# A change to a kernel

A Trainium2 kernel in Tile for eight cores. Each change is traced through the code before it is run; then its result is given, and at the end why.

## The inputs

From the reference program:

~~~python
kernel_name = 'mk_adj_ffn_d1_adj_r2_beff75'
_drawn_inputs = setup_float32
def setup_float32(seed: int=0):
    np.random.seed(seed)
    _w = jnp.asarray
    def _rec_inputs():
        import jax
        import jax.numpy as jnp
        _gk = jax.random.key(0)
        x = -0.0002928 + 1 * jax.random.normal(jax.random.fold_in(_gk, 1), (4096, 256), jnp.float32)
        _a = jax.random.bernoulli(jax.random.fold_in(_gk, 2), 0.000488281, (4096, 4096))
        _a = jnp.logical_or(_a, jnp.swapaxes(_a, -1, -2))
        _a = jnp.logical_or(_a, jnp.eye(4096, dtype=bool))
        _af = _a.astype(jnp.float32)
        _af = _af * jax.random.uniform(jax.random.fold_in(_gk, 3), (4096, 4096), jnp.float32, 0.05, 5.41998)
        adj = _af
        return (x, adj)
    x, adj = _rec_inputs()
    def _L0_gnn_setup():
        import jax, jax.numpy as jnp
        import numpy as np
        N = 4096
        D = 256
        EPS = 1e-12
        key = jax.random.key(0)
        k1, k2 = jax.random.split(key)
        cur = jax.random.normal(k1, (N, D), dtype=jnp.float32)
        incidence_m = jax.random.normal(k2, (N, N), dtype=jnp.float32)
        return {'cur': cur, 'incidence_m': incidence_m}
    _L0_gnn_all = _L0_gnn_setup()
    _L0_gnn_in = {k: v for k, v in _L0_gnn_all.items() if k in ()}
    del _L0_gnn_all
    def _L0_ffn_setup():
        import jax, jax.numpy as jnp
        import numpy as np
        MAX_THRESHOLD = 0.25
        B, S, D, E = (8, 2048, 256, 8)
        key = jax.random.key(0)
        ks = jax.random.split(key, 5)
        scale = 1.0 / np.sqrt(D)
        return {'inputs': jax.random.normal(ks[0], (B, S, D), dtype=jnp.float32), 'W_gate': jax.random.normal(ks[1], (D, E), dtype=jnp.float32) * scale, 'b_gate': jnp.zeros((E,), dtype=jnp.float32), 'W_thr': jax.random.normal(ks[2], (D, 1), dtype=jnp.float32) * scale, 'b_thr': jnp.zeros((1,), dtype=jnp.float32), 'W_exp': jax.random.normal(ks[3], (E, D, D), dtype=jnp.float32) * scale, 'b_exp': jnp.zeros((E, D), dtype=jnp.float32)}
    _L0_ffn_all = _L0_ffn_setup()
    _L0_ffn_in = {k: v for k, v in _L0_ffn_all.items() if k in ('W_gate', 'b_gate', 'W_thr', 'b_thr', 'W_exp', 'b_exp')}
    del _L0_ffn_all
    return {'x': x, 'adj': adj, 'L0_ffn_W_gate': _L0_ffn_in['W_gate'], 'L0_ffn_b_gate': _L0_ffn_in['b_gate'], 'L0_ffn_W_thr': _L0_ffn_in['W_thr'], 'L0_ffn_b_thr': _L0_ffn_in['b_thr'], 'L0_ffn_W_exp': _L0_ffn_in['W_exp'], 'L0_ffn_b_exp': _L0_ffn_in['b_exp']}
def setup_float32(seed=0):
    import zlib
    import numpy as np
    out = dict(_drawn_inputs(seed))
    spreads = {'L0_ffn_b_gate': (0.0, 0.1), 'L0_ffn_b_exp': (0.0, 0.1)}
    factors = {}
    for name, (base, spread) in spreads.items():
        noise = np.random.default_rng([zlib.crc32(name.encode()), seed]).standard_normal(out[name].shape)
        drawn = base * np.exp(spread * noise) if base else spread * noise
        out[name] = jnp.asarray(drawn.astype(out[name].dtype))
    for name, factor in factors.items():
        out[name] = (out[name] * factor).astype(out[name].dtype)
    return out
def setup_inputs():
    return {k: jnp.asarray(v).astype(jnp.bfloat16) for k, v in setup_float32(0).items()}
~~~

## The kernel

This version passes the check below.

~~~python
from concourse import bass, mybir
from concourse.masks import make_identity
BF = mybir.dt.bfloat16
F32 = mybir.dt.float32
A = mybir.AluOpType
AF = mybir.ActivationFunctionType
AX = mybir.AxisListType
ET = mybir.EngineType
GROUP = [list(range(8))]
P, N, D, E = 128, 4096, 256, 8
T = 4
NB = N // P
YW = 258
H = N // 2
def input_shard_spec():
    rows = (("core_a", "core_b", "hbm"), None)
    return {"x": rows, "adj": rows}
class Net:
    def __init__(self, tc, ins, outs, pools):
        self.tc, self.nc, self.ins, self.out = tc, tc.nc, ins, outs[0]
        self.cp, self.ap, self.mp, self.tp, self.wp, self.pp, self.pa, self.pm = pools
        self.adjs, self.mks, self.hs, self.ats, self.accs = {}, {}, {}, {}, {}
        self.x1s, self.zs, self.zts, self.exs, self.gs, self.us, self.rws, self.oms = {}, {}, {}, {}, {}, {}, {}, {}
    def alloc_adj(self):
        self.adjs = {k: [self.ap.tile([P, H], BF, name=f"adj{k}_{h}") for h in range(2)] for k in range(T)}
    def load_adj(self, k, h):
        self.nc.sync.dma_start(out=self.adjs[k][h][:], in_=self.ins["adj"][k * P:(k + 1) * P, h * H:(h + 1) * H])
    def load_weights(self, eng):
        cp, ins = self.cp, self.ins
        self.wg = cp.tile([P, 2, E + 1], BF, name="wg")
        eng.dma_start(out=self.wg[:, :, 0:E], in_=ins["L0_ffn_W_gate"].rearrange("(k p) e -> p k e", p=P))
        eng.dma_start(out=self.wg[:, :, E:E + 1], in_=ins["L0_ffn_W_thr"].rearrange("(k p) e -> p k e", p=P))
        self.bg = cp.tile([1, E + 1], BF, name="bg")
        eng.dma_start(out=self.bg[:, 0:E], in_=ins["L0_ffn_b_gate"].rearrange("(o e) -> o e", o=1))
        eng.dma_start(out=self.bg[:, E:E + 1], in_=ins["L0_ffn_b_thr"].rearrange("(o e) -> o e", o=1))
        self.be = cp.tile([1, E * D], BF, name="be")
        eng.dma_start(out=self.be[:], in_=ins["L0_ffn_b_exp"].rearrange("(o e) f -> o (e f)", o=1))
        self.wx = cp.tile([P, 2, E, D], BF, name="wx")
        for k in range(2):
            eng.dma_start(out=self.wx[:, k], in_=ins["L0_ffn_W_exp"][:, k * P:(k + 1) * P, :].rearrange("e p f -> p e f"))
    def consts(self):
        nc, cp = self.nc, self.cp
        self.ident = cp.tile([P, P], BF, name="ident")
        make_identity(nc, self.ident[:])
        self.ones = cp.tile([1, P], BF, name="ones")
        nc.vector.memset(self.ones[:], 1.0)
        self.mhalf = cp.tile([P, 2], F32, name="mhalf")
        nc.vector.memset(self.mhalf[:], -0.5)
        self.warm = cp.tile([P, 1], F32, name="warm")
        nc.vector.memset(self.warm[:], 0.0)
        nc.scalar.activation(self.warm[:], self.warm[:], AF.Exp)
        self.ym = cp.tile([P, T, YW], BF, name="ym")
        nc.vector.memset(self.ym[:, :, D:YW], 1.0)
    def norm_x(self, xs):
        nc, cp = self.nc, self.cp
        self.xs = xs
        st = cp.tile([P, T, 6], F32, name="st")
        mv = cp.tile([P, T, 2], F32, name="mv")
        rs = [cp.tile([P, 2], F32, name=f"rs{i}") for i in range(2)]
        for i in range(2):
            for t in (2 * i, 2 * i + 1):
                nc.vector.bn_stats(st[:, t], xs[:, t])
                nc.vector.bn_aggr(mv[:, t], st[:, t])
            ve = cp.tile([P, 2], F32, name=f"ve{i}")
            nc.vector.tensor_scalar(ve[:], mv[:, 2 * i:2 * i + 2, 1], 1e-5, None, A.add)
            nc.gpsimd.tensor_tensor(rs[i][:], ve[:], self.mhalf[:], A.pow)
        for t in range(T):
            nc.vector.tensor_scalar(self.ym[:, t, 0:D], xs[:, t], mv[:, t, 0:1], rs[t // 2][:, t % 2:t % 2 + 1], A.subtract, A.mult)
    def count(self, k):
        nc, wp = self.nc, self.wp
        cs = wp.tile([P, 2], F32, name="cs")
        mk = []
        for h in range(2):
            m = self.mp.tile([P, H], BF, name=f"mk{h}")
            nc.vector.tensor_scalar(m[:], self.adjs[k][h][:], 0.0, 0.0, A.is_gt, A.add, accum_out=cs[:, h:h + 1])
            mk.append(m)
        cc = wp.tile([P, 1], F32, name="cc")
        nc.gpsimd.tensor_scalar(cc[:], cs[:, 0:1], cs[:, 1:2], 1e-24, A.add, A.max)
        hh = wp.tile([P, 1], F32, name="hh")
        nc.gpsimd.tensor_tensor(hh[:], cc[:], self.mhalf[:, 0:1], A.pow)
        self.mks[k], self.hs[k] = mk, hh
    def diag(self, k):
        dg = self.wp.tile([P, P], BF, name="dg")
        self.nc.vector.tensor_scalar(dg[:], self.ident[:], self.hs[k][:], None, A.mult)
        self.hs[k] = dg
    def inc(self, k, h):
        nc = self.nc
        m, a = self.mks[k][h], self.adjs[k][h]
        nc.vector.tensor_scalar(m[:], a[:], 0.0, self.hs[k][:], A.is_gt, A.mult)
        nc.vector.tensor_tensor(a[:], a[:], m[:], A.add)
    def flip_add(self, k, gs):
        nc = self.nc
        at = self.ats.setdefault(k, {})
        for g in gs:
            pt = self.pp.tile([P, 4, P], F32, name="pt", tag="pp")
            for j in range(4):
                b = g * 4 + j
                c = slice((b % 16) * P, (b % 16 + 1) * P)
                nc.tensor.matmul(pt[:, j], lhsT=self.adjs[k][b // 16][:, c], rhs=self.ident[:], start=True, stop=False)
                nc.tensor.matmul(pt[:, j], lhsT=self.mks[k][b // 16][:, c], rhs=self.hs[k][:], start=False, stop=True)
            o = self.tp.tile([P, 4, P], BF, name=f"at{g}")
            nc.scalar.copy(o[:], pt[:])
            at[g] = o
    def flip(self, k, qs):
        nc = self.nc
        at = self.ats.setdefault(k, {})
        for q in qs:
            pt = self.pp.tile([P, 8, P], BF, name="ptb", tag="pp")
            for j in range(8):
                b = q * 8 + j
                c = slice((b % 16) * P, (b % 16 + 1) * P)
                nc.tensor.transpose(pt[:, j], self.adjs[k][b // 16][:, c], self.ident[:])
            for s in range(2):
                o = self.tp.tile([P, 4, P], BF, name=f"at{2 * q + s}")
                at[2 * q + s] = o
                nc.scalar.copy(o[:], pt[:, 4 * s:4 * s + 4])
    def main(self, k, bs):
        nc = self.nc
        if 0 in bs:
            self.accs[k] = self.pa.tile([P, D + 1], F32, name="acc")
        acc = self.accs[k]
        for b in bs:
            nc.tensor.matmul(acc[:], lhsT=self.ats[k][b // 4][:, b % 4], rhs=self.ya[:, b // T, b % T, 0:D + 1], start=b == 0, stop=b == NB - 1)
    def resid(self, k):
        nc, wp = self.nc, self.wp
        acc = self.accs[k]
        rd = wp.tile([P, 1], F32, name="rd")
        nc.vector.reciprocal(rd[:], acc[:, D:D + 1])
        x1 = wp.tile([P, D], F32, name="x1")
        nc.vector.scalar_tensor_tensor(x1[:], acc[:, 0:D], rd[:], self.xs[:, k], A.mult, A.add)
        s2 = wp.tile([P, 6], F32, name="s2")
        m2 = wp.tile([P, 2], F32, name="m2")
        r2 = wp.tile([P, 1], F32, name="r2")
        nc.vector.bn_stats(s2[:], x1[:])
        nc.vector.bn_aggr(m2[:], s2[:])
        v2 = wp.tile([P, 1], F32, name="v2")
        nc.vector.tensor_scalar(v2[:], m2[:, 1:2], 1e-5, None, A.add)
        nc.gpsimd.tensor_tensor(r2[:], v2[:], self.mhalf[:, 0:1], A.pow)
        z = wp.tile([P, D], BF, name="z")
        nc.vector.tensor_scalar(z[:], x1[:], m2[:, 0:1], r2[:], A.subtract, A.mult)
        self.x1s[k], self.zs[k] = x1, z
    def zflip(self, k):
        nc = self.nc
        pz = self.pm.tile([P, 2, P], BF, name="pz", tag="pm")
        for c in range(2):
            nc.tensor.transpose(pz[:, c], self.zs[k][:, c * P:(c + 1) * P], self.ident[:])
        zt = self.wp.tile([P, 2, P], BF, name="zt")
        nc.scalar.copy(zt[:], pz[:])
        self.zts[k] = zt
    def gate(self, k):
        nc = self.nc
        zt = self.zts[k]
        pg = self.pm.tile([P, E + 1], F32, name="pg", tag="pm")
        nc.tensor.matmul(pg[:], lhsT=self.ones[:], rhs=self.bg[:], start=True, stop=False)
        for c in range(2):
            nc.tensor.matmul(pg[:], lhsT=zt[:, c], rhs=self.wg[:, c], start=False, stop=c == 1)
        self.gs[k] = pg
    def experts(self, k, qs):
        nc = self.nc
        zt = self.zts[k]
        ex = self.exs.setdefault(k, {})
        for q in qs:
            o = self.pp.tile([P, 2, D], F32, name="ex", tag="pp")
            of = o[:].rearrange("p e f -> p (e f)")
            nc.tensor.matmul(of, lhsT=self.ones[:], rhs=self.be[:, q * 512:(q + 1) * 512], start=True, stop=False)
            for c in range(2):
                nc.tensor.matmul(of, lhsT=zt[:, c], rhs=self.wx[:, c, 2 * q:2 * q + 2].rearrange("p e f -> p (e f)"), start=False, stop=c == 1)
            ex[q] = o
    def softmax(self, k):
        nc, wp = self.nc, self.wp
        pg = self.gs[k]
        nm = wp.tile([P, 1], F32, name="nm")
        nc.vector.tensor_reduce(nm[:], pg[:, 0:E], axis=AX.X, op=A.max, negate=True)
        th = wp.tile([P, 1], F32, name="th")
        nc.scalar.activation(th[:], pg[:, E:E + 1], AF.Tanh, scale=0.5)
        ep = wp.tile([P, E], F32, name="ep")
        sm = wp.tile([P, 1], F32, name="sm")
        nc.scalar.activation(ep[:], pg[:, 0:E], AF.Exp, bias=nm[:], accum_out=sm[:])
        t2 = wp.tile([P, 1], F32, name="t2")
        nc.vector.tensor_scalar(t2[:], th[:], 1.0, 0.125, A.add, A.mult)
        t3 = wp.tile([P, 1], F32, name="t3")
        nc.vector.tensor_scalar(t3[:], t2[:], sm[:], None, A.mult)
        u = wp.tile([P, E], F32, name="u")
        nc.vector.tensor_scalar(u[:], ep[:], t3[:], 0.0, A.subtract, A.max)
        ws = wp.tile([P, 1], F32, name="ws")
        nc.vector.reduce_sum(ws[:], u[:], axis=AX.X)
        w1 = wp.tile([P, 1], F32, name="w1")
        nc.vector.scalar_tensor_tensor(w1[:], ws[:], 0.0, ws[:], A.is_equal, A.add)
        rw = wp.tile([P, 1], F32, name="rw")
        nc.vector.reciprocal(rw[:], w1[:])
        un = wp.tile([P, E], F32, name="un")
        nc.vector.tensor_scalar(un[:], u[:], rw[:], None, A.mult)
        self.us[k] = un
    def combine(self, k):
        nc, wp = self.nc, self.wp
        om = wp.tile([P, D], BF, name="om")
        prev = self.x1s[k]
        for e in range(E):
            nx = om if e == E - 1 else wp.tile([P, D], F32, name="cmb")
            nc.vector.scalar_tensor_tensor(nx[:], self.exs[k][e // 2][:, e % 2], self.us[k][:, e:e + 1], prev[:], A.mult, A.add)
            prev = nx
        self.oms[k] = om
def kernel(tc, ins, outs):
    nc = tc.nc
    pool = lambda n, b, **kw: tc.tile_pool(name=n, bufs=b, **kw)
    PS = dict(space=bass.MemoryType.PSUM)
    with (
        pool("const", 1) as cp, pool("adjp", 1) as ap, pool("mkp", 2) as mp, pool("tp", 2) as tp, pool("work", 3) as wp,
        pool("pp", 5, **PS) as pp, pool("pa", 2, **PS) as pa, pool("pm", 1, **PS) as pm,
        nc.allow_non_contiguous_dma(reason="small weights"),
        tc.manual_schedule(),
    ):
        n = Net(tc, ins, outs, (cp, ap, mp, tp, wp, pp, pa, pm))
        xs = cp.tile([P, T, D], BF, name="xs")
        n.ya = ya = cp.tile([P, 8, T, YW], BF, name="ya")
        oa = [cp.tile([P, 8, D], BF, name=f"oa{k}") for k in range(T)]
        nc.sync.dma_start(out=xs[:], in_=ins["x"][:, :].rearrange("(t p) d -> p t d", p=P))
        with tc.collective(replica_groups=GROUP, shared_outs=[ya[:]], sems=1) as cc:
            n.alloc_adj()
            n.load_adj(0, 0)
            n.load_adj(0, 1)
            n.load_adj(1, 0)
            n.consts()
            n.norm_x(xs)
            inc = cc.remote_dma_broadcast_einops(ya[:].rearrange("p r t w -> p r (t w)"), n.ym[:].rearrange("p t w -> p (t w)"), remote_sem=cc.sems[0], repeat="R p f -> S p R f")
            cc.wait_inc(cc.sems[0], inc, acquire=[ya[:]])
        nc.vector.memset(n.adjs[1][1][:, 0:1], 0.0)
        n.load_adj(1, 1)
        n.load_adj(2, 0)
        n.load_adj(2, 1)
        n.load_weights(nc.sync)
        n.load_adj(3, 0)
        n.load_adj(3, 1)
        allb = range(NB)
        n.count(0)
        n.diag(0)
        n.flip_add(0, range(8))
        n.count(1)
        n.diag(1)
        n.flip_add(1, range(8))
        n.count(2)
        n.inc(2, 0)
        n.inc(2, 1)
        n.main(0, allb)
        n.resid(0)
        n.flip(2, range(4))
        n.zflip(0)
        n.gate(0)
        n.count(3)
        n.softmax(0)
        n.main(1, allb)
        n.experts(0, range(4))
        with tc.collective(replica_groups=GROUP, shared_outs=[o[:] for o in oa], sems=T) as co:
            def send(k):
                i = co.remote_dma_broadcast_einops(oa[k][:], n.oms[k][:], remote_sem=co.sems[k], repeat="R p f -> S p R f")
                co.wait_inc(co.sems[k], i, acquire=[oa[k][:]])
                nc.sync.dma_start(out=outs[0][:, :].rearrange("(r t p) d -> t p r d", t=T, p=P)[k], in_=oa[k][:])
            n.combine(0)
            send(0)
            n.resid(1)
            n.inc(3, 0)
            n.inc(3, 1)
            n.zflip(1)
            n.gate(1)
            n.main(2, range(0, 16))
            n.softmax(1)
            n.flip(3, range(4))
            n.main(2, range(16, 32))
            n.experts(1, range(4))
            n.combine(1)
            send(1)
            n.resid(2)
            n.main(3, range(0, 16))
            n.zflip(2)
            n.gate(2)
            n.softmax(2)
            n.main(3, range(16, 32))
            n.resid(3)
            n.experts(2, range(4))
            n.combine(2)
            send(2)
            n.zflip(3)
            n.gate(3)
            n.experts(3, range(4))
            n.softmax(3)
            n.combine(3)
            send(3)
~~~

## The check

Each version is built for the chip and then run in the instruction-level simulator with its race detector on. The run must end, and the outputs must be finite and agree with the reference within bounds. A version can fail by a data race, a semaphore race, a deadlock, NaN or inf, wrong values, a read of memory that it has not written, or a refusal by the build. The simulator fills memory that was never written with NaN and refuses most reads of bytes that still belong to an earlier tile. Tile gives a tile its slot at its first write; tiles of one tag take their slots in the order in which the code first writes them, while other ready work may be reordered; a deadlock over slots is found when the kernel is built. The race detector takes semaphore waits and drains, with what follows from them, as order. Queue order serves between TensorE's matmuls and transposes, except in the row-tile case below; on another engine it does not order a compute instruction's write after an earlier compute instruction's read, whatever the distance. It also counts as data races, when nothing orders them, two engines on one PSUM bank and 32-partition quadrant, reads included; two matmuls from different row tiles of one tiling mode into one bank and quadrant; and two Pool instructions in which different Q7 cores both read or both write the same 16 partitions, the cores being counted from each operand's start partition. A wait on an engine's compute instruction covers its earlier compute instructions. Most reads of SBUF or PSUM bytes last written under another tensor's name are refused, padding included.

## Change 1, to the kernel above

~~~diff
--- before.py
+++ after.py
@@ -12,15 +12,17 @@
 NB = N // P
 YW = 258
 H = N // 2
+SPLIT = 4
 def input_shard_spec():
     rows = (("core_a", "core_b", "hbm"), None)
     return {"x": rows, "adj": rows}
 class Net:
     def __init__(self, tc, ins, outs, pools):
         self.tc, self.nc, self.ins, self.out = tc, tc.nc, ins, outs[0]
-        self.cp, self.ap, self.mp, self.tp, self.wp, self.pp, self.pa, self.pm = pools
+        self.cp, self.ap, self.mp, self.tp, self.wp, self.pp, self.pa = pools
         self.adjs, self.mks, self.hs, self.ats, self.accs = {}, {}, {}, {}, {}
         self.x1s, self.zs, self.zts, self.exs, self.gs, self.us, self.rws, self.oms = {}, {}, {}, {}, {}, {}, {}, {}
+        self.prs, self.prevs = {}, {}
     def alloc_adj(self):
         self.adjs = {k: [self.ap.tile([P, H], BF, name=f"adj{k}_{h}") for h in range(2)] for k in range(T)}
     def load_adj(self, k, h):
@@ -33,8 +35,8 @@
         self.bg = cp.tile([1, E + 1], BF, name="bg")
         eng.dma_start(out=self.bg[:, 0:E], in_=ins["L0_ffn_b_gate"].rearrange("(o e) -> o e", o=1))
         eng.dma_start(out=self.bg[:, E:E + 1], in_=ins["L0_ffn_b_thr"].rearrange("(o e) -> o e", o=1))
-        self.be = cp.tile([1, E * D], BF, name="be")
-        eng.dma_start(out=self.be[:], in_=ins["L0_ffn_b_exp"].rearrange("(o e) f -> o (e f)", o=1))
+        self.be = cp.tile([E, D], BF, name="be")
+        eng.dma_start(out=self.be[:], in_=ins["L0_ffn_b_exp"][:, :])
         self.wx = cp.tile([P, 2, E, D], BF, name="wx")
         for k in range(2):
             eng.dma_start(out=self.wx[:, k], in_=ins["L0_ffn_W_exp"][:, k * P:(k + 1) * P, :].rearrange("e p f -> p e f"))
@@ -141,7 +143,7 @@
         self.x1s[k], self.zs[k] = x1, z
     def zflip(self, k):
         nc = self.nc
-        pz = self.pm.tile([P, 2, P], BF, name="pz", tag="pm")
+        pz = self.pp.tile([P, 2, P], BF, name="pz", tag="pp")
         for c in range(2):
             nc.tensor.transpose(pz[:, c], self.zs[k][:, c * P:(c + 1) * P], self.ident[:])
         zt = self.wp.tile([P, 2, P], BF, name="zt")
@@ -150,7 +152,7 @@
     def gate(self, k):
         nc = self.nc
         zt = self.zts[k]
-        pg = self.pm.tile([P, E + 1], F32, name="pg", tag="pm")
+        pg = self.pp.tile([P, E + 1], F32, name="pg", tag="pp")
         nc.tensor.matmul(pg[:], lhsT=self.ones[:], rhs=self.bg[:], start=True, stop=False)
         for c in range(2):
             nc.tensor.matmul(pg[:], lhsT=zt[:, c], rhs=self.wg[:, c], start=False, stop=c == 1)
@@ -162,9 +164,8 @@
         for q in qs:
             o = self.pp.tile([P, 2, D], F32, name="ex", tag="pp")
             of = o[:].rearrange("p e f -> p (e f)")
-            nc.tensor.matmul(of, lhsT=self.ones[:], rhs=self.be[:, q * 512:(q + 1) * 512], start=True, stop=False)
             for c in range(2):
-                nc.tensor.matmul(of, lhsT=zt[:, c], rhs=self.wx[:, c, 2 * q:2 * q + 2].rearrange("p e f -> p (e f)"), start=False, stop=c == 1)
+                nc.tensor.matmul(of, lhsT=zt[:, c], rhs=self.wx[:, c, 2 * q:2 * q + 2].rearrange("p e f -> p (e f)"), start=c == 0, stop=c == 1)
             ex[q] = o
     def softmax(self, k):
         nc, wp = self.nc, self.wp
@@ -191,14 +192,36 @@
         un = wp.tile([P, E], F32, name="un")
         nc.vector.tensor_scalar(un[:], u[:], rw[:], None, A.mult)
         self.us[k] = un
-    def combine(self, k):
-        nc, wp = self.nc, self.wp
-        om = wp.tile([P, D], BF, name="om")
+    def products(self, k):
+        nc, wp = self.nc, self.wp
+        un, ex = self.us[k], self.exs[k]
+        ub = wp.tile([P, E], BF, name="ub")
+        nc.vector.tensor_copy(ub[:], un[:])
+        pu = self.pp.tile([E, P], BF, name="pu", tag="pp")
+        nc.tensor.transpose(pu[:], ub[:], self.ident[:])
+        ut = wp.tile([E, P], BF, name="ut")
+        nc.scalar.copy(ut[:], pu[:])
+        pr = wp.tile([P, E - SPLIT, D], BF, name="pr")
+        for e in range(SPLIT, E):
+            nc.scalar.activation(pr[:, e - SPLIT], ex[e // 2][:, e % 2], AF.Copy, scale=un[:, e:e + 1])
+        self.prs[k] = pr, ut
+    def chain(self, k):
+        nc, wp = self.nc, self.wp
         prev = self.x1s[k]
-        for e in range(E):
-            nx = om if e == E - 1 else wp.tile([P, D], F32, name="cmb")
+        for e in range(SPLIT):
+            nx = wp.tile([P, D], F32, name="cmb")
             nc.vector.scalar_tensor_tensor(nx[:], self.exs[k][e // 2][:, e % 2], self.us[k][:, e:e + 1], prev[:], A.mult, A.add)
             prev = nx
+        self.prevs[k] = prev
+    def total(self, k):
+        nc, wp = self.nc, self.wp
+        pr, ut = self.prs[k]
+        ps = self.pp.tile([P, D], F32, name="ps", tag="pp")
+        nc.tensor.matmul(ps[:], lhsT=ut[:], rhs=self.be[:], start=True, stop=False)
+        for e in range(E - SPLIT):
+            nc.tensor.matmul(ps[:], lhsT=self.ident[:], rhs=pr[:, e], start=False, stop=e == E - SPLIT - 1)
+        om = wp.tile([P, D], BF, name="om")
+        nc.vector.tensor_tensor(om[:], ps[:], self.prevs[k][:], A.add)
         self.oms[k] = om
 def kernel(tc, ins, outs):
     nc = tc.nc
@@ -206,11 +229,11 @@
     PS = dict(space=bass.MemoryType.PSUM)
     with (
         pool("const", 1) as cp, pool("adjp", 1) as ap, pool("mkp", 2) as mp, pool("tp", 2) as tp, pool("work", 3) as wp,
-        pool("pp", 5, **PS) as pp, pool("pa", 2, **PS) as pa, pool("pm", 1, **PS) as pm,
+        pool("pp", 6, **PS) as pp, pool("pa", 2, **PS) as pa,
         nc.allow_non_contiguous_dma(reason="small weights"),
         tc.manual_schedule(),
     ):
-        n = Net(tc, ins, outs, (cp, ap, mp, tp, wp, pp, pa, pm))
+        n = Net(tc, ins, outs, (cp, ap, mp, tp, wp, pp, pa))
         xs = cp.tile([P, T, D], BF, name="xs")
         n.ya = ya = cp.tile([P, 8, T, YW], BF, name="ya")
         oa = [cp.tile([P, 8, D], BF, name=f"oa{k}") for k in range(T)]
@@ -220,12 +243,12 @@
             n.load_adj(0, 0)
             n.load_adj(0, 1)
             n.load_adj(1, 0)
+            n.load_adj(1, 1)
             n.consts()
             n.norm_x(xs)
             inc = cc.remote_dma_broadcast_einops(ya[:].rearrange("p r t w -> p r (t w)"), n.ym[:].rearrange("p t w -> p (t w)"), remote_sem=cc.sems[0], repeat="R p f -> S p R f")
             cc.wait_inc(cc.sems[0], inc, acquire=[ya[:]])
-        nc.vector.memset(n.adjs[1][1][:, 0:1], 0.0)
-        n.load_adj(1, 1)
+        nc.vector.memset(n.adjs[2][0][:, 0:1], 0.0)
         n.load_adj(2, 0)
         n.load_adj(2, 1)
         n.load_weights(nc.sync)
@@ -238,50 +261,59 @@
         n.count(1)
         n.diag(1)
         n.flip_add(1, range(8))
+        n.main(0, allb)
         n.count(2)
         n.inc(2, 0)
         n.inc(2, 1)
-        n.main(0, allb)
         n.resid(0)
-        n.flip(2, range(4))
+        n.main(1, range(0, 16))
         n.zflip(0)
         n.gate(0)
+        n.main(1, range(16, 32))
+        n.softmax(0)
+        n.flip(2, range(4))
+        n.experts(0, range(4))
         n.count(3)
-        n.softmax(0)
-        n.main(1, allb)
-        n.experts(0, range(4))
+        n.resid(1)
+        n.products(0)
+        n.chain(0)
+        n.main(2, range(0, 16))
+        n.total(0)
+        n.zflip(1)
+        n.gate(1)
+        n.inc(3, 0)
+        n.inc(3, 1)
+        n.main(2, range(16, 32))
+        n.softmax(1)
         with tc.collective(replica_groups=GROUP, shared_outs=[o[:] for o in oa], sems=T) as co:
             def send(k):
                 i = co.remote_dma_broadcast_einops(oa[k][:], n.oms[k][:], remote_sem=co.sems[k], repeat="R p f -> S p R f")
                 co.wait_inc(co.sems[k], i, acquire=[oa[k][:]])
                 nc.sync.dma_start(out=outs[0][:, :].rearrange("(r t p) d -> t p r d", t=T, p=P)[k], in_=oa[k][:])
-            n.combine(0)
             send(0)
-            n.resid(1)
-            n.inc(3, 0)
-            n.inc(3, 1)
-            n.zflip(1)
-            n.gate(1)
-            n.main(2, range(0, 16))
-            n.softmax(1)
             n.flip(3, range(4))
-            n.main(2, range(16, 32))
             n.experts(1, range(4))
-            n.combine(1)
-            send(1)
+            n.products(1)
+            n.chain(1)
             n.resid(2)
             n.main(3, range(0, 16))
+            n.total(1)
+            send(1)
             n.zflip(2)
             n.gate(2)
             n.softmax(2)
             n.main(3, range(16, 32))
+            n.experts(2, range(4))
             n.resid(3)
-            n.experts(2, range(4))
-            n.combine(2)
+            n.products(2)
+            n.chain(2)
+            n.total(2)
             send(2)
             n.zflip(3)
             n.gate(3)
             n.experts(3, range(4))
             n.softmax(3)
-            n.combine(3)
+            n.products(3)
+            n.chain(3)
+            n.total(3)
             send(3)
~~~

### Trace

1. Hunks in order.
- `SPLIT = 4`; seven pools instead of eight, and new dicts `prs`, `prevs`.
- `be` goes from `[1, E*D]` to `[E, D]`, with a plain load.
- `pz` and `pg` move from tag `pm` to `pp`.
- `experts` drops the K=1 bias matmul and uses `start=c == 0`.
- `combine` splits into `products` (ScalarE products for experts 4..7, a transpose of the weights), `chain` (VectorE, experts 0..3) and `total` (PE sum in `ps`, one VectorE add).
- Pool `pp` grows to 6 and `pm` goes.
- `load_adj(1, 1)` moves before the first broadcast; the memset now touches `adjs[2][0]`.
- The schedule is reordered, and `total(0)` lies before the second collective.

2. Names. `Net` unpacks `cp, ap, mp, tp, wp, pp, pa`, and the call passes those seven. `zflip` and `gate` were the only users of `self.pm`, and both now say `self.pp`. `combine` is called nowhere. Each `total(k)` follows `products(k)` and `chain(k)`, so `prs[k]` and `prevs[k]` exist. Closed.

3. PSUM space. Six banks for `pp` and two for `pa` make 8. `pt` and `ex` are each 512 fp32, 2048 bytes, one bank. `ps` is 1024 bytes and `pu` 256 bytes. It fits exactly. New SBUF is mainly `pr`, 4*256*2 = 2048 bytes times 3, with large pools of about 32 KiB adj, 16 KiB mk, 16 KiB at and under 50 KiB const. That is far below 208 KiB.

4. Can the `pp` ring deadlock? The test is whether each new tile finds a slot whose last access is earlier in the code. After `flip_add(1)` all `pt` are copied.
- `pz0` takes slot 1 and `pg0` slot 2. `softmax(0)` reads `pg0` before `flip(2)`, whose `ptb` take 3, 4, 5, 6.
- `experts(0)` takes 1, 2, 3, 4: `pz0` and `pg0` are finished, and the first two `ptb` copied by ScalarE.
- `pu0` takes 5, with five tiles live at most. `ps0` takes 6.
- `pz1` takes 1 and `pg1` 2, whose `ex` tiles q0 and q1 were read by `chain(0)`.
- `flip(3)` takes 3 and 4 (read by the `products(0)` activations), 5 (`pu0` copied) and 6 (`ps0` read by the add of `total(0)`).
- k=1: `ex` in 1..4, after `softmax(1)`; `pu1` 5, `ps1` 6.
- k=2: `pz2` 1, `pg2` 2, `ex` in 3..6 after `total(1)`, `pu2` 1, `ps2` 2.
- k=3: `pz3` 3, `pg3` 4, `ex` in 5, 6, 1, 2. `softmax(3)` comes after, so `pg3` plus four `ex` is five live. `pu3` takes 3. `ps3` takes 4, free after `softmax(3)`.
Every wait points backwards in the code, even under strict rotation. No cycle.

5. `pa`, two slots. `acc0` and `acc1` are live together. `main(2, range(0, 16))` creates the third after `resid(0)`, and `main(3, range(0, 16))` the fourth after `resid(1)`. Closed by those positions.

6. `tp`, two slots per `at` tag. `flip(2)` needs the k=0 tiles, whose reader `main(0, allb)` is earlier. `flip(3)` needs the k=1 tiles, read by both halves of `main(1, ...)`, also earlier. Closed.

7. `mkp`, two slots. `count(2)` follows `flip_add(0)`. `count(3)` needs the k=1 masks, finished in `flip_add(1)`. `inc(3, 0)` and `inc(3, 1)` follow `count(3)` and precede `flip(3)`. `hs[2]` and `hs[3]` are still the `[P, 1]` `hh`, since `diag` runs only for 0 and 1.

8. `work`, three slots. In `chain`, `cmb` number four takes the slot of number one, already read by the second step. The last `cmb` lives until `total(k)`. `chain(1)` follows `total(0)`, `chain(2)` follows `total(1)`, and `chain(3)` follows `total(2)`. `x1`: `resid(3)` reuses slot 0 after `chain(0)`. `zt3` reuses `zt0` after `experts(0)`. `om3` needs `om0`, whose last reader is the broadcast in `send(0)`, earlier; that send depends on nothing later in the code on any core. No deadlock.

9. `be` and the bias. The DMA writes `[8, 256]`, and the matmul takes `lhsT=ut` `[8, 128]` and `rhs=be` `[8, 256]`, giving `[128, 256]`. Row p receives sum over e of un[p,e]*be[e], which is the bias the old chain added expert by expert. All eight partitions of both operands are written before use.

10. The transpose. `ub` is `[128, 8]` bf16 and `pu` is `[8, 128]` bf16: output dtype equals input dtype as the PSUM page of the Trainium skill requires, with an even unit-step run starting on a bank. ScalarE copies `pu` to `ut`, all eight partitions. Legal.

11. Accumulation flags. In `experts`, c=0 has `start=True` over all 512 columns, so its bank is cleared and overwritten; c=1 adds. In `total`, the K=8 matmul starts the group on all 128 partitions and 256 columns. Then e=0..3 run with `start=False`, and e=3 equals `E - SPLIT - 1` and stops. `ident.T @ pr` is `pr`, so four products are added. Do stale bits left in reused banks matter? `start=True` clears the bank's bits on the quadrants its output touches, which for `ex` and `ps` are all four. Closed.

12. Row tiles. The K=8 matmul and the K=128 matmuls share the `ps` bank. The hazard is different row tiles of one tiling mode. The short one starts at row 0 and is the only one of its kind in the group, and the others span the full array. TensorE completes matmuls in program order per the Trainium skill's TensorE page, so the writes are ordered.

13. Bank sharing between ScalarE and VectorE. ScalarE reads experts 4..7, which are `ex[2]` and `ex[3]`; VectorE reads 0..3, which are `ex[0]` and `ex[1]`. Each tile owns a bank, so the parallel reads never meet. `ps` is read only by VectorE after the last matmul.

14. Operand legality. The activation `AF.Copy` reads fp32 PSUM, writes bf16 SBUF and takes `scale=un[:, e:e + 1]`, a per-partition fp32 pointer; the bias is left at its default. The ScalarE page allows a pointer scale. It names no ban for Copy, though the tables page mentions special operand handling for it, so a builder restriction is a small residual risk. The final `tensor_tensor` has one PSUM input (`ps`) and one SBUF input, within VectorE's limit.

15. The moved load and memset. `adjs[1][1]` is now written wholly by its DMA before `count(1)`. `memset(n.adjs[2][0][:, 0:1], 0.0)` is followed by `load_adj(2, 0)` over the same bytes; the tracked write-after-write makes the DMA wait, and `count(2)` reads the loaded data. No zero survives.

16. Collective. `oms[0]` is produced before the context and read in `send(0)` within it. Semaphores `co.sems[0..3]` are each used once, sends go in order 0, 1, 2, 3, and every core runs the same order. `oa[k]` has no earlier writer. No semaphore passed as `remote_sem` is reused.

17. Precision. `pr` and `ub` round to bf16, a relative error near 0.2 to 0.4 percent on weighted terms, summed in fp32 PSUM before the bf16 output. That is comparable to the output rounding. No new division or exponent arises.

18. Weighing. No fault is established. The riskiest new access is the reuse of `pp` banks across `pu`, `ps` and the held `ex` tiles; it closes because `chain(k)` and the `products(k)` activations precede the next reuse. The Copy with pointer scale is the remaining small doubt. The forecast is a pass.

Verdict before the run: it passes the check (chance of passing: 88 in 100).

### Result

The version passed the check.

## Why change 1 passed

A near version deadlocked:

~~~text
concourse.bass_interp.DeadlockException: Deadlock detected!
Tile ps_934 (needed by I-935, InstMatmult from kernel.py::220) is waiting for a slot of tag 'pm' of pool 'pm' (bufs=1); all of that tag's slots are held by pg_924.
If the tiles on a line above must be live at the same time, raise bufs= for their tag or give some of them another tag.
Core 0, ins I-936, InstMatmult from kernel.py::222 deadlocked waiting for instruction I-935, InstMatmult from kernel.py::220 to start in instruction I-936
Core 0, ins I-937, InstMatmult from kernel.py::222 deadlocked waiting for instruction I-936, InstMatmult from kernel.py::222 to start in instruction I-937
[cut]
~~~

From that version to this one (the hunks that bear on the fault; 3 others are left out):

~~~diff
--- before.py
+++ after.py
@@ -153,5 +153,5 @@
         nc = self.nc
         zt = self.zts[k]
-        pg = self.pm.tile([P, E + 1], F32, name="pg", tag="pm")
+        pg = self.pp.tile([P, E + 1], F32, name="pg", tag="pp")
         nc.tensor.matmul(pg[:], lhsT=self.ones[:], rhs=self.bg[:], start=True, stop=False)
         for c in range(2):
@@ -217,5 +217,5 @@
         nc, wp = self.nc, self.wp
         pr, ut = self.prs[k]
-        ps = self.pm.tile([P, D], F32, name="ps", tag="pm")
+        ps = self.pp.tile([P, D], F32, name="ps", tag="pp")
         nc.tensor.matmul(ps[:], lhsT=ut[:], rhs=self.be[:], start=True, stop=False)
         for e in range(E - SPLIT):
@@ -230,9 +230,9 @@
     with (
         pool("const", 1) as cp, pool("adjp", 1) as ap, pool("mkp", 2) as mp, pool("tp", 2) as tp, pool("work", 3) as wp,
-        pool("pp", 5, **PS) as pp, pool("pa", 2, **PS) as pa, pool("pm", 1, **PS) as pm,
+        pool("pp", 6, **PS) as pp, pool("pa", 2, **PS) as pa,
         nc.allow_non_contiguous_dma(reason="small weights"),
         tc.manual_schedule(),
     ):
-        n = Net(tc, ins, outs, (cp, ap, mp, tp, wp, pp, pa, pm))
+        n = Net(tc, ins, outs, (cp, ap, mp, tp, wp, pp, pa))
         xs = cp.tile([P, T, D], BF, name="xs")
         n.ya = ya = cp.tile([P, 8, T, YW], BF, name="ya")
@@ -308,10 +308,9 @@
             n.products(2)
             n.chain(2)
+            n.total(2)
+            send(2)
             n.zflip(3)
             n.gate(3)
-            n.experts(3, range(2))
-            n.total(2)
-            n.experts(3, range(2, 4))
-            send(2)
+            n.experts(3, range(4))
             n.softmax(3)
             n.products(3)
~~~

The place most likely to break is the slot order of the small PSUM tiles `pz`, `pg`, `pu` and `ps`. `pg` stays live until `softmax(k)` reads it, and `ps` is first written in `total(k)`.

In the near version `pg` and `ps` both had tag `pm` with `bufs=1`; the lines of `pz` and `pu` are not printed. There `n.gate(3)` came before `n.total(2)`, and `n.softmax(3)` came after both. The message says `ps_934` waits for the `pm` slot held by `pg_924`. That `pg` is the one of `gate(3)`: the numbers 925 to 933 between `pg_924` and `ps_934` fit exactly the three matmuls of `gate(3)` and the two tiles and four matmuls of `experts(3, range(2))`, and then comes `total(2)`. Its readers come later in code order, and on VectorE the reduce of `softmax(3)` stands behind the add of `total(2)`, which needs `ps`. That closes a cycle, found at build.

This version writes `n.total(2)` and `send(2)` before `n.zflip(3)`, so `ps` is read before the next `pg` is first written. It also puts the four tiles in `pp` with `pool("pp", 6, **PS)`. The tail then holds `pg` and four `ex`, five tiles in six slots, so `pu` has the sixth, and `ps` can take the slot of `pg` once `softmax(3)` has read it. Either edit alone would seem to break the reported cycle (not run). The deciding rule is in the message: a tile waits while all slots of its tag are held.

The trace in hindsight. The forecast was right. Step 4 decided it: it walked the `pp` tiles in code order, counted `pg3` and four `ex` as five live tiles against six slots, and placed `pu3` and `ps3` after `softmax(3)`. That is the hazard on which the near version stopped. Step 8 made the matching check for `cmb`, `x1`, `zt` and `om`.



The doubt left open in step 14, `AF.Copy` with a pointer scale, is settled for the build and the simulator. So is the precision estimate of step 17, which gave no bound of the check. Neither result is chip evidence.

To carry over. When a change adds PSUM tiles to a shared tag or moves their first writes, list that tag's tiles in code order and check that a slot is released by a reader earlier than each new first write, above all between a `gate` and its `softmax`.
